# A change to a kernel

A Trainium2 kernel in raw Bass. Each change is traced through the code before it is run; then its result is given, and at the end why.

## The inputs

From the reference program:

~~~python
kernel_name = 'mk_seq_postln_d1_jaxref_r8_a663a2'
~~~

The reference program's inputs, by name, type and shape:

~~~text
L0_attn_x: float32 [1, 2048, 256]
L0_attn_Wq: float32 [256, 256]
L0_attn_Wkv_down: float32 [256, 64]
L0_attn_Wk_up: float32 [64, 256]
L0_attn_Wv_up: float32 [64, 256]
L0_ffn_gate_w: float32 [16, 256]
L0_ffn_w1: float32 [16, 176, 256]
L0_ffn_w2: float32 [16, 256, 176]
L0_ffn_w3: float32 [16, 176, 256]
L0_ffn_sw1: float32 [352, 256]
L0_ffn_sw2: float32 [256, 352]
L0_ffn_sw3: float32 [352, 256]
~~~

## The kernel

This version passes the check below. Parts that the changes do not touch are left out, as marked.

~~~python
from contextlib import ExitStack
from itertools import product
import numpy as np
import concourse.bass as bass
from concourse import mybir
F32 = mybir.dt.float32
F32R = mybir.dt.float32r
BF16 = mybir.dt.bfloat16
I32 = mybir.dt.int32
U32 = mybir.dt.uint32
ALU = mybir.AluOpType
ACT = mybir.ActivationFunctionType
AX = mybir.AxisListType
P = 128
HEADS, DH, LATENT = 16, 16, 64
NOPE = DH // 4
# ... lines 17 to 19 left out
CH = 512
TPC = CH // P
GH = 4
UNITS_PER_CHUNK = HEADS // GH
# ... lines 24 to 27 left out
PARTS = ((0, 0), (0, 1), (1, 0))
# ... lines 29 to 34 left out
TURN_BANKS = 4
LAST_MAX_BANKS = TURN_BANKS - 2
RAW_BUFS = 2
INTER = 176
EXPERTS = 16
TOP_K = 2
HALF = INTER // 2
SHARED_INTER = 2 * INTER
GROUPS = (128, 128, 96)
RING = 4
PROB_BUFS = 3
def build_program(nc, t, out):
    S, E = t["x"].shape
    NCH = S // CH
    TT = S // P
    EARLY = TT - TPC
    SLOTS = (S * TOP_K + EXPERTS * (P - 1)) // P
    NG = len(GROUPS)
    SHARED = NCH * NG
    UNITS = NCH * UNITS_PER_CHUNK
    KT = E // P
    SCALE = 1.0 / float(np.sqrt(DH))
    steps = [(u, b) for u in range(UNITS) for b in range(TPC * (u // UNITS_PER_CHUNK + 1))]
    first_step = {}
    for s, (u, b) in enumerate(steps):
        first_step.setdefault(u, s)
    first_step[UNITS] = len(steps)
# ... lines 62 to 76 left out
    NS = len(steps)
# ... lines 78 to 85 left out
    at = NS
    for u in reversed(range(UNITS)):
        at = min(at, first_step[u] - MAX_AHEAD)
        for bank in reversed(max_banks(u)):
# ... lines 90 to 95 left out
    at = NS
    for c in reversed(range(NCH)):
        for job in reversed(projection_jobs(c)):
# ... lines 99 to 106 left out
        after = last_bank_at[u] + 1 if last_bank_at[u] >= 0 else -1
# ... lines 108 to 126 left out
    LAST_C = NCH - 1
    FREE_AT = next(s for s in aux_at if ("rope", LAST_C, 7) in aux_at[s]) + 3
    TURN_AT = first_step[UNITS - 1] - 2
    UP_EACH = 5
    UP_LOAD_AT = tuple(FREE_AT + UP_EACH * q for q in range(4))
# ... lines 132 to 139 stand in the diff
        aux_at[TURN_AT + EARLY // 2 + c].append(("logit", c, 0))
        aux_at[TURN_AT + EARLY // 2 + c + 1].insert(0, ("turned", c, 0))
    CHOOSE_AT = TURN_AT + EARLY // 2 + LAST_C
# ... lines 143 to 157 left out
    for job in prologue:
# ... lines 159 to 169 left out
    for n, turn in enumerate(turns):
        bank = n % TURN_BANKS if n < first_alone else LAST_MAX_BANKS + n % 2
# ... lines 172 to 175 left out
    TOKEN, BEST, WEIGHTS, ROW = E, E + 1, E + 2, E + 4
# ... lines 177 to 179 left out
    with ExitStack() as ctx:
        def sb(name, shape, dt=F32):
            return ctx.enter_context(nc.sbuf_tensor(name, shape, dt))
        def ps(name, shape):
            return ctx.enter_context(nc.psum_tensor(name, shape, F32))
        def sem(name):
            return ctx.enter_context(nc.semaphore(name))
# ... lines 187 to 198 stand in the diff
        v_ones = lay("v_ones", late, 30720, [P, TT, HEADS, DH + 1])
        w_split = lay("w_split", early, 0, [P, 2, 2048], F32R)
        x_raw = lay("x_raw", early, 4096, [P, KT, CH])
# ... lines 202 to 204 left out
        by_cos = lay("by_cos", early, 9216, [P, 256])
        by_sin = lay("by_sin", early, 9472, [P, 256])
        roped = lay("roped", early, 9728, [P, 2, 256])
# ... lines 208 to 215 stand in the diff
        gate_raw = lay("gate_raw", early, 12792, [P, KT, EXPERTS])
        gate = lay("gate_sb", early, 12824, [P, 2, KT, EXPERTS], F32R)
        row = lay("row", early, 12888, [P, 4, TT])
        before_b = lay("before_b", early, 12952, [P, P], BF16)
# ... lines 220 to 249 stand in the diff
        mx = sb("mx", [P, 2, GH * TPC, NCH + 1])
        mx_row = sb("mx_row", [P, 2, GH * TPC])
        m_rows = sb("m_rows", [GH * TPC, 2, 2, P], F32R)
# ... lines 253 to 281 left out
        gate_ps = [banks_ps[:, 0], banks_ps[:, 1]]
        up_ps = [banks_ps[:, 2], banks_ps[:, 3]]
        y_ps = [banks_ps[:, 4], banks_ps[:, 7]]
        xt_ps = [banks_ps[:, 5], banks_ps[:, 6]]
# ... lines 286 to 306 left out
        pe_scores = sem("pe_scores")
        pe_max = sem("pe_max")
        pe_pv = sem("pe_pv")
        pe_aux = sem("pe_aux")
# ... lines 311 to 328 left out
        shared_loaded = sem("shared_loaded")
        experts_loaded = sem("experts_loaded")
# ... lines 331 to 333 left out
        pe_gate = sem("pe_gate")
        pe_up = sem("pe_up")
        pe_shared = sem("pe_shared")
        wide_silu_done = sem("wide_silu_done")
        wide_hidden_done = sem("wide_hidden_done")
        hidden_low = sem("hidden_low")
        shared_taken = sem("shared_taken")
        x1t_high = sem("x1t_high")
        x1t_low = sem("x1t_low")
        weights_high = sem("weights_high")
        weights_low = sem("weights_low")
        hidden_high = sem("hidden_high")
# ... lines 346 to 357 stand in the diff
        xt_copied = sem("xt_copied")
        pe_gu = sem("pe_gu")
# ... lines 360 to 365 left out
        results_loaded = [[sem(f"results_loaded{r}_{k}") for k in range(TOP_K)] for r in range(2)]
# ... lines 367 to 370 left out
        sums_ready = sem("sums_ready")
# ... lines 372 to 374 left out
        rows_stored = sem("rows_stored")
# ... lines 376 to 383 left out
        def pairs_of(j, j0, back=0):
# ... lines 385 to 390 left out
        def over_slots(eng, body, end):
            for j in range(LEAD):
                body(j, j % RING, j)
            with eng.Fori(0, TURNS) as turn:
                for k in range(UNROLL):
# ... lines 396 to 401 stand in the diff
            for b in range(TT // TPC):
                if b >= 2:
                    eng.wait_ge(sums_ready, 2 * (b - 1))
# ... lines 405 to 435 left out
        def _(sp):
# ... lines 437 to 461 left out
            def store_piece(c, n):
# ... lines 463 to 465 left out
                for two in range(2):
                    rows = slice(two * (P // 2), (two + 1) * (P // 2))
# ... lines 468 to 470 left out
                if is_q:
                    sp.wait_ge(kq_stored[0], 16 * 6 * (piece // 2 + 1))
                    if piece > 1:
                        sp.wait_ge(k_stacked, 16 * (piece // 2))
                    sp.dma_start(k_stack[0:STACK, 4 * m:4 * m + 4, c * CH:(c + 1) * CH].bitcast(F32),
                                 kq_dram[c, n - 1].rearrange("two copy (d j) n -> (two copy d) j n", j=GH)).then_inc(k_stacked, 16)
                    sp.wait_ge(kq_stored[1], 16 * 6 * (piece // 2 + 1))
            def load_up(q):
                if q:
                    sp.wait_ge(weights_low, q + 1)
                sp.dma_start(up_raw, t["s_up"][:, q // 2, q % 2, :]).then_inc(shared_loaded, 16)
            def clear_slots(i):
                j = i * RING
                n = min(RING, SLOTS - j)
                if i == 0:
                    sp.wait_ge(zeros_ready, 3)
                sp.dma_start(slot_x[j * P:(j + n) * P].rearrange("(i p) n -> p i n", p=P), blank[:, 0:n]).then_inc(slots_cleared, 16)
            def load_rows(c):
# ... lines 489 to 496 stand in the diff
            for s in range(-1, END):
                for job in aux_at.get(s, ()):
# ... lines 499 to 510 left out
                if FREE_AT <= s < NS:
                    sp.wait_ge(pe_scores, GH * s)
                if s in UP_LOAD_AT:
                    load_up(UP_LOAD_AT.index(s))
                if s in CLEAR_AT:
                    clear_slots(CLEAR_AT.index(s))
                if s in ROWS_AT:
# ... lines 518 to 537 stand in the diff
                    sp.wait_ge(routed, pairs_of(j, j0, RING))
                sp.dma_start(xg[:, r, :], slot_x[bass.ds(j * P, P), :]).then_inc(xg_loaded[r], 16)
            over_slots(sp, load, SLOTS)
            load_results(sp, 0)
# ... lines 542 to 548 stand in the diff
            chain = [0]
            def link(ins):
                chain[0] += 1
                ins.then_inc(pool_chain, 1)
                pool.wait_ge(pool_chain, chain[0])
            def split(hi, lo, src, done):
                link(nc.gpsimd.tensor_scalar(hi, src, 1.0, 0.0, ALU.mult, ALU.add))
                nc.gpsimd.tensor_tensor(lo, src, hi.bitcast(F32), ALU.subtract).then_inc(done, 1)
            def split_x(c):
                pool.wait_ge(x_loaded, 16 * (c + 1))
                pool.wait_ge(pe_aux, aux_no[("rope", c - 1, 7)])
# ... lines 560 to 623 left out
            pool.wait_ge(ones_ready, 16 * (NCH - 1))
# ... lines 625 to 638 left out
                    blank_slots()
            def scatter(x, i0, tiles_of):
# ... lines 641 to 647 stand in the diff
                pool.wait_ge(x1_loaded[c], 16)
            scatter(x1[0], 0, range(1))
            inverse_deviation(LAST_C)
# ... lines 651 to 653 left out
            def store(j, r, j0):
# ... lines 655 to 657 left out
                pool.indirect_dma_start(out=token_y, out_offset=bass.IndirectOffsetOnAxis(ap=dest[:, j0 % (2 * RING):j0 % (2 * RING) + 1], axis=0),
                                        in_=ys[:, r, :], in_offset=None).then_inc(ys_stored[r], 16)
# ... lines 660 to 667 left out
        def _(act):
# ... lines 669 to 721 left out
            for s in range(NS):
# ... lines 723 to 725 left out
                for h in range(GH):
# ... lines 727 to 738 left out
                    if h == 3 and s == FREE_AT:
                        act.dma_start(gate_raw, t["gate"]).then_inc(small_loaded, 16)
                        act.dma_start(consts, t["consts"]).then_inc(small_loaded, 16)
                    if h == 3 and s == FREE_AT + 8:
                        act.wait_ge(small_loaded, 32)
                        nc.scalar.activation(gate[:, 0], gate_raw, ACT.Copy).then_inc(weights_high, 1)
                    if h == 3 and s in UP_SPLIT_AT:
                        q = UP_SPLIT_AT.index(s)
# ... lines 747 to 752 stand in the diff
                    act.wait_ge(hidden_done, n - 1)
                nc.scalar.activation(silu[:, par], gate_ps[par][:, 0:INTER], ACT.Silu).then_inc(silu_done, 1)
            def shared_item(n):
                b, g = divmod(n, NG)
# ... lines 757 to 774 stand in the diff
                    exp_gates(1)
            def slot_tile(j, r, j0):
# ... lines 777 to 783 stand in the diff
            over_slots(act, slot_tile, SLOTS)
            gate_of(SLOTS - 1, (SLOTS - 1) % 2, SLOTS - 1)
            load_results(act, 1)
# ... lines 787 to 793 stand in the diff
        def _(pe):
            def bank_free(turn):
                before = turn_before[turn]
                if before in max_no:
                    pe.wait_ge(max_done, max_no[before])
                elif before:
                    wait_read(pe, before)
                return bank_of(turn)
            def projection(job):
# ... lines 803 to 815 left out
                elif kind == "rope":
# ... lines 817 to 838 left out
                    last.then_inc(pe_aux, 1)
                else:
                    aux = bank_free(job)
                    for i in range(2):
                        tok = slice((2 * n + i) * P, (2 * n + i + 1) * P)
                        for a in range(2):
# ... lines 845 to 853 stand in the diff
                for i in range(TPC):
                    last = nc.tensor.transpose(bank[:, i * EXPERTS:(i + 1) * EXPERTS], logits_t[:, i * P:(i + 1) * P],
                                               ident[0:EXPERTS, 0:EXPERTS])
# ... lines 857 to 865 left out
            def run_aux(job):
                if job[0] == "x1t":
# ... lines 868 to 874 left out
                    last.then_inc(pe_aux, 1)
                elif job[0] == "logit":
# ... lines 877 to 883 stand in the diff
                elif job[0] == "ranks":
                    pe.wait_ge(consts2_ready, 2)
                    pe.wait_ge(members_ready, 1)
                    rank_matmuls(bank_free(job), 0, EARLY).then_inc(pe_aux, 1)
                elif job[0] == "maxima":
                    pe.wait_ge(mx_ready, job[1] + 1)
                    aux = bank_free(job)
                    nc.tensor.transpose(aux[0:GH * TPC, 0:P], mx_row[:, job[1] % 2, :], ident[:]).then_inc(pe_aux, 1)
                elif job[0] == "out":
# ... lines 893 to 896 left out
                    last.then_inc(pe_aux, 1)
                else:
                    projection(job)
            def max_bank(bank):
# ... lines 901 to 904 left out
                own = kb == c
# ... lines 906 to 973 left out
            for s in range(NS + 1):
                banks, jobs = quarters(max_at[s]), quarters(aux_at[s], 2)
                for half in range(2):
# ... lines 977 to 980 left out
                    for job in jobs[half]:
                        run_aux(job)
# ... lines 983 to 1005 stand in the diff
            def turn_hidden(n, par, n0):
                pe.wait_ge(hidden_done, n + 1)
# ... lines 1008 to 1013 left out
            def down(n, par, n0, e):
# ... lines 1015 to 1017 left out
                elif n0 == 0:
                    pe.wait_ge(shared_taken, 2 * NCH)
# ... lines 1020 to 1023 left out
            def down_shared(n):
                b, g = divmod(n, NG)
                rows = GROUPS[g]
                pe.wait_ge(hidden_low, n + 1)
                if g == 0 and b:
                    pe.wait_ge(shared_taken, 2 * b)
# ... lines 1030 to 1036 stand in the diff
            def turn_last_rows():
                pe.wait_ge(x1_ready, TPC * NCH)
                wait_read(pe, ("out", UNITS - 1))
                for p in range(2):
                    for i in range(2):
                        for k in range(KT):
                            last = nc.tensor.transpose(xt_ps[p][:, (2 * i + k) * P:(2 * i + k + 1) * P],
                                                       x1[1][:, 2 * p + i, k * P:(k + 1) * P], ident[:])
# ... lines 1045 to 1051 stand in the diff
            def last_ranks():
                pe.wait_ge(members_ready, 2)
                rank_matmuls(xt_ps[0], EARLY + 1, TPC).then_inc(pe_late, 1)
            pe.wait_ge(weights_low, 5)
            for n in range(SHARED):
# ... lines 1057 to 1063 left out
                if n == 1:
                    pe.wait_ge(weights_low, 6)
                if n >= 1:
                    down_shared(n - 1)
                if n == 6:
                    last_ranks()
# ... lines 1070 to 1076 stand in the diff
            def expert_of(j):
                return pe.value_load(expert[0:1, bass.ds(j, 1)], min_val=0, max_val=EXPERTS - 1)
# ... lines 1079 to 1095 stand in the diff
                    turn_hidden(j - 1, (j0 + 1) % 2, j0 - 1)
                if j0 >= 2:
                    down(j - 2, j0 % 2, j0 - 2, bass.ds(before, 1))
# ... lines 1099 to 1103 left out
        def _(dve):
            chain = [0]
            def link(ins):
                chain[0] += 1
                ins.then_inc(dve_chain, 1)
                dve.wait_ge(dve_chain, chain[0])
# ... lines 1110 to 1137 left out
            def fold_maxima(u):
                c = u // UNITS_PER_CHUNK
                dve.wait_ge(max_done, max_no[max_banks(u)[-1]])
                if u >= 2:
                    dve.wait_ge(pe_aux, aux_no[("maxima", u - 2)])
                nc.vector.tensor_reduce(mx_row[:, u % 2, :], mx[:, u % 2, :, 0:c + 2], AX.X, ALU.max)\
                  .then_inc(mx_ready, 1)
            def read_aux(job):
                dve.wait_ge(pe_aux, aux_no[job])
                kind = job[0]
                aux = bank_of(job)
                if kind == "latent":
                    if job[1]:
                        dve.wait_ge(pe_aux, aux_no[("rope", job[1] - 1, 5)])
                        dve.wait_ge(dve_read, by_dve[("latent", job[1] - 1, 0)])
                    link(nc.vector.tensor_copy(latent_hi[LATENT:P], aux[LATENT:P]))
                    link(nc.vector.tensor_copy(latent[0:LATENT], aux[0:LATENT]))
                    nc.vector.tensor_tensor(latent[LATENT:P], aux[LATENT:P], latent_hi[LATENT:P].bitcast(F32),
# ... lines 1156 to 1165 stand in the diff
                elif kind == "logit":
                    nc.vector.tensor_copy(logits_t, aux[0:EXPERTS]).then_inc(dve_read, 1)
                elif kind == "turned":
# ... lines 1169 to 1171 left out
                elif kind == "ranks":
                    r = aux[:, 0:(EARLY + 1) * EXPERTS].rearrange("p (i e) -> p i e", e=EXPERTS)
                    link(nc.vector.tensor_copy(tiles[:, 0, :], r[:, EARLY, :]))
                    nc.vector.tensor_copy(place[:, 0:EARLY], r[:, 0:EARLY, :]).then_inc(dve_read, 1)
# ... lines 1176 to 1214 left out
            def row_variance():
                nc.vector.tensor_scalar(var_eps[:], mean_var[:, :, 1], EPS, None, ALU.add).then_inc(var_ready, 1)
            def norm_rows(c, i):
# ... lines 1218 to 1220 left out
                nc.vector.tensor_scalar(to, summed[:, i, :], mean_var[:, i, 0:1],
                                        rstd[:, i:i + 1], ALU.subtract, ALU.mult).then_inc(x1_ready, 1)
            def low_gate():
                dve.wait_ge(weights_high, 1)
                nc.vector.tensor_tensor(gate[:, 1], gate_raw, gate[:, 0].bitcast(F32), ALU.subtract).then_inc(weights_low, 1)
            def low_up(q):
# ... lines 1227 to 1236 stand in the diff
                        row_stats(i) if k else add_rows(norm_at[s - i], i)
                if s - NORM_POW in norm_at and k in (0, 2):
                    row_variance() if k else row_moments()
# ... lines 1240 to 1302 left out
            def write_slots(late):
# ... lines 1304 to 1307 left out
                rows = x1[late]
# ... lines 1309 to 1343 left out
            def experts_of():
# ... lines 1345 to 1351 left out
                nc.vector.tensor_scalar(expert[:], expert_f[:, 0, :], float(EXPERTS - 1), None, ALU.min).then_inc(experts_ready, 1)
            def low_last_rows():
# ... lines 1354 to 1362 stand in the diff
                nc.vector.tensor_copy(logits_t, xt_ps[0][0:EXPERTS]).then_inc(late_copied, 1)
            def last_softmax():
                dve.wait_ge(pe_late, 4)
# ... lines 1366 to 1375 left out
            for s in range(NS + 1):
# ... lines 1377 to 1390 left out
                if s in UP_SPLIT_AT:
                    low_up(UP_SPLIT_AT.index(s))
# ... lines 1393 to 1400 stand in the diff
                    second_choice(0)
                if s == CHOOSE_AT + 6:
# ... lines 1403 to 1418 left out
            def wide_hide(n):
                rows = GROUPS[n % NG]
                dve.wait_ge(wide_silu_done, n + 1)
# ... lines 1422 to 1445 stand in the diff
                    last_rows()
                if n == 2:
# ... lines 1448 to 1464 left out
            def route(j, n, r, j0):
                at = slice(j0 % (2 * RING), j0 % (2 * RING) + n)
                rows = xg[:, r:r + n]
                for k in range(n):
                    dve.wait_ge(xg_loaded[r + k], loads_of(j + k, j0 + k))
                for k, op in enumerate((ALU.is_equal, ALU.not_equal)):
                    nc.vector.tensor_tensor(which[:, at, k], rows[:, :, BEST], expert_f[:, 0, bass.ds(j, n)], op).then_inc(route_step, 1)
                dve.wait_ge(route_step, 2 * j + 2)
                nc.vector.tensor_tensor(part_w[:, at], which[:, at], rows[:, :, WEIGHTS:ROW], ALU.mult).then_inc(route_step, 2)
                nc.vector.scalar_tensor_tensor(out=dest[:, at], in0=which[:, at, 1], scalar=float(S), in1=rows[:, :, TOKEN],
# ... lines 1475 to 1480 stand in the diff
                dve.wait_ge(pe_y, j + 1)
                dve.wait_ge(routed, pairs_of(j, j0))
                nc.vector.tensor_scalar(ys[:, r, :], y_ps[j0 % 2][:, 0:E], weight[:, j0 % (2 * RING):j0 % (2 * RING) + 1], None, ALU.mult)\
                  .then_inc(y_taken, 1)
# ... lines 1485 to 1490 stand in the diff
                else:
                    take_shared(NCH - 1)
# ... lines 1493 to 1498 left out
            dve.wait_ge(shared_taken, 2 * NCH)
            for b in range(TT // TPC):
# ... lines 1501 to 1510 stand in the diff
                link(last)
                nc.vector.tensor_scalar(var_eps2[:, at], mean_var2[:, at, 1], EPS, None, ALU.add).then_inc(var2_ready, 1)
                nc.vector.tensor_scalar(neg_mean[:, at], mean_var2[:, at, 0], -1.0, None, ALU.mult).then_inc(var2_ready, 1)
def layout(inputs):
    a = {k.removeprefix("L0_"): np.asarray(v) for k, v in inputs.items()}
    x = a["attn_x"][0]
    S = x.shape[0]
    even, odd = list(range(NOPE, DH, 2)), list(range(NOPE + 1, DH, 2))
    own = list(range(NOPE)) + even + odd
# ... lines 1520 to 1532 left out
    s_dn = np.zeros((len(GROUPS) * P, s_up.shape[0]), np.float32)
    s_dn[:SHARED_INTER] = a["ffn_sw2"].T
    up = np.concatenate([w1, w3], axis=1).transpose(0, 2, 1)
# ... lines 1536 to 1557 left out
def kernel(**inputs):
# ... lines 1559 to 1561 left out
    S, E = arrays["x"].shape
# ... lines 1563 to 1569 left out
~~~

## The check

Each version is built for the chip and then run in the instruction-level simulator with its race detector on. The run must end, and the outputs must be finite and agree with the reference within bounds. A version can fail by a data race, a semaphore race, a deadlock, NaN or inf, wrong values, a read of memory that it has not written, or a refusal by the build. The simulator fills memory that was never written with NaN and refuses most reads of bytes that still belong to an earlier tile. The race detector takes semaphore waits and drains, with what follows from them, as order. Queue order serves between TensorE's matmuls and transposes, except in the row-tile case below; on another engine it does not order a compute instruction's write after an earlier compute instruction's read, whatever the distance. It also counts as data races, when nothing orders them, two engines on one PSUM bank and 32-partition quadrant, reads included; two matmuls from different row tiles of one tiling mode into one bank and quadrant; and two Pool instructions in which different Q7 cores both read or both write the same 16 partitions, the cores being counted from each operand's start partition. A wait on an engine's compute instruction covers its earlier compute instructions. Most reads of SBUF or PSUM bytes last written under another tensor's name are refused, padding included.

## Change 1, to the kernel above

~~~diff
--- before.py
+++ after.py
@@ -132,8 +132,11 @@
     UP_SPLIT_AT = tuple(FREE_AT + 12 + UP_EACH * q for q in range(4))
     CLEAR_AT = tuple(FREE_AT + 9 + 2 * i for i in range((SLOTS + RING - 1) // RING))
     ROWS_AT = tuple(FREE_AT + 34 + 2 * c for c in range(LAST_C))
-    EXPERT_UP_AT = tuple(first_step[UNITS - 3] + 1 + 3 * e for e in range(5)) + \
-        tuple(first_step[UNITS - 2] + 1 + 2 * e for e in range(6)) + tuple(first_step[UNITS - 1] + 1 + 2 * e for e in range(5))
+    SPLIT_ORDER = (0, 1, 12, 2, 3, 4, 13, 5, 6, 7, 14, 15, 8, 9, 10, 11)
+    ALONE = 7
+    EXPERT_UP_AT = tuple(first_step[UNITS - 3] + 3 + 5 * n for n in range(3)) + \
+        tuple(first_step[UNITS - 2] + 1 + 4 * n for n in range(4)) + tuple(first_step[UNITS - 1] + 1 + 3 * n for n in range(5))
+    ALONE_AT = tuple(first_step[UNITS - 1] + 4 + n for n in range(ALONE))
     for p in range(EARLY // 2):
         aux_at[TURN_AT + p].append(("x1t", p, 0))
     for c in range(LAST_C):
@@ -187,12 +190,12 @@
         early = (nc.sbuf_base + 31) // 32 * 32
         sb("early", [P, 13312])
         late = early + 4 * 13312
-        sb("late", [P, 35072])
-        w_raw = sb("w_raw", [P, 2048])
+        sb("late", [P, 37120])
         def words(of, at, n):
             return of[:, at:at + n]
         def lay(name, region, at, shape, dt=F32):
             return nc.alloc_sbuf_tensor_at(name, shape, dt, offset=region + 4 * at)[:]
+        w_raw = lay("w_raw", late, 35072, [P, 2048])
         k_stack = lay("k_stack", late, 0, [ROWS, HEADS // 2, S], F32R)
         q_stack = lay("q_stack", late, 16384, [ROWS, 4, GH, CH], F32R)
         probs = lay("probs", late, 24576, [P, PROB_BUFS, GH, CH])
@@ -208,8 +211,9 @@
         kq_stage = lay("kq_stage", early, 10240, [P, 2, 2, CH], F32R)
         latent = lay("latent", early, 12288, [P, CH], F32R)
         latent_hi = lay("latent_hi", early, 12800, [P, CH], F32R)
-        x1_t = [lay("x1t_first", early, 0, [P, 2, KT, LAST_C * CH], F32R), lay("x1t_last", late, 22032, [P, 2, KT, CH], F32R)]
-        x1 = [lay("x1_first", early, 6144, [P, EARLY, ROW]), lay("x1_last", late, 20992, [P, TPC, ROW])]
+        x1_t = [lay(f"x1t{c}", early, 2048 * c, [P, 2, KT, CH], F32R) for c in range(LAST_C)]
+        x1_t.append(lay("x1t_last", early, 0, [P, 2, KT, CH], F32R))
+        x1 = [lay("x1_first", early, 6144, [P, EARLY, ROW]), lay("x1_last", late, 22528, [P, TPC, ROW])]
         shared_up = lay("shared_up", early, 9264, [P, 2, KT, 2, SHARED_INTER], F32R)
         up_raw = lay("up_raw", early, 12080, [P, SHARED_INTER])
         consts = lay("consts", early, 12432, [P, 356])
@@ -220,30 +224,29 @@
         ones_b = lay("ones_b", early, 13016, [P, P], BF16)
         tiles = lay("tiles", early, 13080, [P, 12, EXPERTS])
         blank = lay("blank", early, 0, [P, RING, ROW])
-        yg = lay("yg", early, 0, [P, 2, TOP_K, TPC, E])
-        ys = lay("ys", early, 4096, [P, RING, E])
-        hidden = lay("hidden", early, 5120, [P, 2, INTER])
-        hidden_t = lay("hidden_t", early, 5472, [HALF, 2, 2, P])
-        stats2 = lay("stats2", early, 5984, [P, TT, 6])
-        mean_var2 = lay("mean_var2", early, 6080, [P, TT, 2])
-        w_up = lay("w_up_sb", late, 0, [P, EXPERTS, KT, 2 * INTER])
-        w_dn = lay("w_dn_sb", late, 11264, [HALF, EXPERTS, 2, E])
-        shared_dn = lay("shared_dn", late, 19456, [P, 2, NG, E], F32R)
-        dn_raw = lay("dn_raw", late, 20992, [P, NG, E])
-        x_tok_last = lay("x_tok_last", late, 20992, [P, TPC, E])
-        wide_silu = lay("wide_silu", late, 24576, [P, 2, CH])
-        wide_hidden = lay("wide_hidden", late, 25600, [P, 2, CH])
-        hidden_split = lay("hidden_split", late, 26624, [P, 2, 2, CH], F32R)
-        xg = lay("xg", late, 28672, [P, RING, ROW])
-        xg_t = lay("xg_t", late, 29712, [P, 2, KT, P])
-        silu = lay("silu", late, 30224, [P, 2, INTER])
-        base = lay("base", late, 30720, [P, TT, E])
-        var_eps2, rstd2, neg_mean, shift = (lay(name, late, 34816 + TT * n, [P, TT])
+        xg = lay("xg", early, 2048, [P, RING, ROW])
+        xg_t = lay("xg_t", early, 3088, [P, 2, 2, KT, P], F32R)
+        silu = lay("silu", early, 4112, [P, 2, INTER])
+        hidden = lay("hidden", early, 4464, [P, 2, INTER])
+        hidden_t = lay("hidden_t", early, 4816, [HALF, 2, 2, P])
+        ys = lay("ys", early, 0, [P, RING, E])
+        stats2 = lay("stats2", early, 1024, [P, TT, 6])
+        mean_var2 = lay("mean_var2", early, 1120, [P, TT, 2])
+        w_up_raw = lay("w_up_raw", late, 0, [P, EXPERTS, 2, KT, 2 * INTER])
+        w_up = lay("w_up_split", late, 0, [P, EXPERTS, 2, KT, 2 * INTER], F32R)
+        w_dn = lay("w_dn_sb", late, 28928, [HALF, EXPERTS, 2, E])
+        yg = lay("yg", late, 0, [P, 2, TOP_K, TPC, E])
+        x_tok_last = lay("x_tok_last", late, 22528, [P, TPC, E])
+        dn_raw = lay("dn_raw", late, 23568, [P, NG, E])
+        shared_dn = [lay("dn_high", late, 24576, [P, NG, E], F32R), lay("dn_low", late, 23568, [P, NG, E], F32R)]
+        wide = lay("wide", late, 25344, [P, 2, CH])
+        hidden_split = lay("hidden_split", late, 26368, [P, 2, 2, CH], F32R)
+        var_eps2, rstd2, neg_mean, shift = (lay(name, late, 24336 + TT * n, [P, TT])
                                             for n, name in enumerate(("var_eps2", "rstd2", "neg_mean", "shift")))
-        part_w = lay("part_w", late, 34880, [P, 2 * RING, TOP_K])
-        which = lay("which", late, 34896, [P, 2 * RING, TOP_K])
-        weight = lay("weight", late, 34912, [P, 2 * RING])
-        dest = lay("dest", late, 34920, [P, 2 * RING], I32)
+        part_w = lay("part_w", late, 24400, [P, 2 * RING, TOP_K])
+        which = lay("which", late, 24416, [P, 2 * RING, TOP_K])
+        weight = lay("weight", late, 24432, [P, 2 * RING])
+        dest = lay("dest", late, 24440, [P, 2 * RING], I32)
         ident = sb("ident", [P, P])
         ident_b = sb("ident_b", [P, P], BF16)
         mask_b = sb("mask_b", [P, P], BF16)
@@ -346,12 +349,16 @@
         pe_late = sem("pe_late")
         late_copied = sem("late_copied")
         tokens_loaded = sem("tokens_loaded")
+        up_loaded = [sem(f"up_loaded{n}") for n in range(EXPERTS)]
+        up_high = sem("up_high")
+        up_low = sem("up_low")
+        xt_low = sem("xt_low")
         shift_ready = sem("shift_ready")
         exps_ready = sem("exps_ready")
         members_ready = sem("members_ready")
         slots_ready = sem("slots_ready")
         experts_ready = sem("experts_ready")
-        scattered = sem("scattered")
+        scattered = [sem(f"scattered{c}") for c in range(NCH)]
         xg_loaded = [sem(f"xg_loaded{r}") for r in range(RING)]
         ys_stored = [sem(f"ys_stored{r}") for r in range(RING)]
         pe_xt = sem("pe_xt")
@@ -396,6 +403,8 @@
                     body(turn * UNROLL + (LEAD + k), (LEAD + k) % RING, LEAD + k)
             for j in range(LOOP_END, end):
                 body(j, j % RING, j)
+        def sum_of(b):
+            return x1[1][:, :, 0:E] if b == LAST_C else x1[0][:, b * TPC:(b + 1) * TPC, 0:E]
         def load_results(eng, k):
             for r in range(RING):
                 eng.wait_ge(ys_stored[r], 16 * ((SLOTS - 1 - r) // RING + 1))
@@ -489,8 +498,9 @@
                 sp.wait_ge(x1_stored, 16 * (c + 1))
                 sp.dma_start(x1[0][:, c * TPC:(c + 1) * TPC, 0:E],
                              x1_dram[c * CH:(c + 1) * CH].rearrange("(p i) n -> p i n", p=P)).then_inc(x1_loaded[c], 16)
-            def load_expert_up(e):
-                sp.dma_start(w_up[:, e], t["w_up"][:, e]).then_inc(experts_loaded, 16)
+            def load_expert_up(n):
+                e = SPLIT_ORDER[n]
+                sp.dma_start(w_up_raw[:, e, 0], t["w_up"][:, e]).then_inc(up_loaded[n], 16)
             def load_expert_down(e0, e1):
                 sp.dma_start(w_dn[:, e0:e1], t["w_dn"][:, e0:e1]).then_inc(experts_loaded, 16)
             load_chunk(1)
@@ -518,20 +528,17 @@
                     load_rows(ROWS_AT.index(s))
                 if s in EXPERT_UP_AT:
                     load_expert_up(EXPERT_UP_AT.index(s))
-                if s == first_step[UNITS - 2] + 10:
-                    load_expert_down(10, 13)
-                if s == first_step[UNITS - 2] + 12:
-                    load_expert_down(13, EXPERTS)
-                if s == first_step[UNITS - 1]:
-                    sp.dma_start(dn_raw, t["s_dn"]).then_inc(shared_loaded, 16)
-                if s == first_step[UNITS - 1] + 11:
-                    load_expert_down(0, 2)
-            sp.wait_ge(weights_low, 6)
+            sp.wait_ge(pe_scores, GH * NS)
+            sp.dma_start(dn_raw, t["s_dn"]).then_inc(shared_loaded, 16)
             sp.dma_start(x_tok[LAST_C], t["x"][LAST_C * CH:, :].rearrange("(i p) n -> p i n", p=P)).then_inc(tokens_loaded, 16)
-            sp.wait_ge(pe_scores, GH * NS)
-            load_expert_down(2, 6)
-            load_expert_down(6, 10)
-            sp.wait_ge(scattered, 16 * TOP_K * TT)
+            for n in range(4):
+                sp.wait_ge(pe_gate, 2 * n + 1)
+                load_expert_up(EXPERTS - 4 + n)
+                load_expert_down(3 * n, 3 * n + 3)
+            sp.wait_ge(experts_ready, 1)
+            load_expert_down(12, EXPERTS)
+            for c in range(NCH):
+                sp.wait_ge(scattered[c], 16 * TOP_K * TPC)
             def load(j, r, j0):
                 if j0 >= RING:
                     sp.wait_ge(pe_xt, j + (1 - RING))
@@ -542,7 +549,7 @@
             for b in range(TT // TPC):
                 sp.wait_ge(rows_ready, b + 1)
                 sp.dma_start(out[b * CH:(b + 1) * CH].rearrange("(i p) n -> p i n", p=P),
-                             base[:, b * TPC:(b + 1) * TPC]).then_inc(rows_stored, 16)
+                             sum_of(b)).then_inc(rows_stored, 16)
             sp.wait_ge(rows_stored, 16 * (TT // TPC))
         @block.gpsimd
         def _(pool):
@@ -641,7 +648,7 @@
                 for i in tiles_of:
                     for k in range(TOP_K):
                         pool.indirect_dma_start(out=slot_x, out_offset=bass.IndirectOffsetOnAxis(ap=slot[:, k, i0 + i:i0 + i + 1], axis=0),
-                                                in_=x[:, i, :], in_offset=None).then_inc(scattered, 16)
+                                                in_=x[:, i, :], in_offset=None).then_inc(scattered[(i0 + i) // TPC], 16)
             pool.wait_ge(slots_ready, 1)
             pool.wait_ge(slots_cleared, 16 * ((SLOTS + RING - 1) // RING))
             for c in range(LAST_C):
@@ -747,6 +754,8 @@
                         act.wait_ge(shared_loaded, 16 * (q + 1))
                         nc.scalar.activation(shared_up[:, 0, q // 2, q % 2, :], up_raw, ACT.Copy).then_inc(weights_high, 1)
             copy_output(UNITS - 1)
+            act.wait_ge(shared_loaded, 16 * 5)
+            nc.scalar.activation(shared_dn[0], dn_raw, ACT.Copy).then_inc(weights_high, 1)
             def gate_of(n, par, n0):
                 act.wait_ge(pe_gu, n + 1)
                 if n0 >= 2:
@@ -757,18 +766,23 @@
                 rows = GROUPS[g]
                 act.wait_ge(pe_gate, n + 1)
                 if n >= 2:
-                    act.wait_ge(wide_hidden_done, n - 1)
-                nc.scalar.activation(wide_silu[0:rows, n % 2], gate_ps[n % 2][0:rows], ACT.Silu).then_inc(wide_silu_done, 1)
+                    act.wait_ge(hidden_low, n - 1)
+                nc.scalar.activation(wide[0:rows, n % 2], gate_ps[n % 2][0:rows], ACT.Silu).then_inc(wide_silu_done, 1)
                 act.wait_ge(wide_hidden_done, n + 1)
                 if n >= 2:
                     act.wait_ge(pe_shared, n - 1)
-                nc.scalar.activation(hidden_split[0:rows, n % 2, 0], wide_hidden[0:rows, n % 2], ACT.Copy).then_inc(hidden_high, 1)
+                nc.scalar.activation(hidden_split[0:rows, n % 2, 0], wide[0:rows, n % 2], ACT.Copy).then_inc(hidden_high, 1)
             for n in range(SHARED):
                 shared_item(n)
+                if ALONE + n < EXPERTS:
+                    e = SPLIT_ORDER[ALONE + n]
+                    act.wait_ge(up_loaded[ALONE + n], 16)
+                    act.wait_ge(up_high, ALONE + n)
+                    nc.scalar.activation(w_up[:, e, 1], w_up_raw[:, e, 0], ACT.Copy).then_inc(up_high, 1)
                 if n == 2:
                     for p in range(2):
                         act.wait_ge(pe_late, p + 1)
-                        nc.scalar.activation(x1_t[1][:, 0, :, 2 * p * P:2 * (p + 1) * P].rearrange("p k (i n) -> p k i n", i=2),
+                        nc.scalar.activation(x1_t[LAST_C][:, 0, :, 2 * p * P:2 * (p + 1) * P].rearrange("p k (i n) -> p k i n", i=2),
                                              xt_ps[p].rearrange("p (i k n) -> p k i n", i=2, k=KT), ACT.Copy)\
                           .then_inc(x1t_high, 1)
                 if n == 4:
@@ -777,7 +791,7 @@
                 act.wait_ge(pe_xt, j + 1)
                 if j0 >= 2:
                     act.wait_ge(pe_gu, j - 1)
-                nc.scalar.activation(xg_t[:, j0 % 2], xt_ps[j0 % 2][:, 0:E].rearrange("p (k n) -> p k n", k=KT), ACT.Copy)\
+                nc.scalar.activation(xg_t[:, j0 % 2, 0], xt_ps[j0 % 2][:, 0:E].rearrange("p (k n) -> p k n", k=KT), ACT.Copy)\
                   .then_inc(xt_copied, 1)
                 if j0:
                     gate_of(j - 1, (j0 + 1) % 2, j0 - 1)
@@ -787,7 +801,7 @@
             for b in range(TT // TPC):
                 act.wait_ge(shift2_ready, b + 1)
                 for i in range(b * TPC, (b + 1) * TPC):
-                    last = nc.scalar.activation(base[:, i, :], base[:, i, :], ACT.Identity, bias=shift[:, i:i + 1],
+                    last = nc.scalar.activation(sum_of(b)[:, i % TPC, :], sum_of(b)[:, i % TPC, :], ACT.Identity, bias=shift[:, i:i + 1],
                                                 scale=rstd2[:, i:i + 1])
                 last.then_inc(rows_ready, 1)
         @block.tensor
@@ -845,9 +859,9 @@
                             last = nc.tensor.matmul(aux[:, 256 * i:256 * i + 256], latent[:, tok], wv[:, a, :],
                                                     start=(a == 0), stop=(a == 1))
                     last.then_inc(pe_aux, 1)
-            def logit_matmuls(bank, x_of, tok):
+            def logit_matmuls(bank, x_of):
                 for n, (k, (a, g)) in enumerate(product(range(KT), PARTS)):
-                    last = nc.tensor.matmul(bank[0:EXPERTS], gate[:, g, k, :], x_of[:, a, k, tok],
+                    last = nc.tensor.matmul(bank[0:EXPERTS], gate[:, g, k, :], x_of[:, a, k, :],
                                             start=(n == 0), stop=(n == 3 * KT - 1))
                 return last
             def turn_logits(bank):
@@ -877,7 +891,7 @@
                     c = job[1]
                     pe.wait_ge(weights_low, 1)
                     wait_read(pe, ("x1t", 2 * c + 1, 0))
-                    logit_matmuls(bank_free(job), x1_t[0], slice(c * CH, (c + 1) * CH)).then_inc(pe_aux, 1)
+                    logit_matmuls(bank_free(job), x1_t[c]).then_inc(pe_aux, 1)
                 elif job[0] == "turned":
                     wait_read(pe, ("logit", job[1], 0))
                     turn_logits(bank_free(job)).then_inc(pe_aux, 1)
@@ -983,23 +997,22 @@
                     if half and s % 2 == 0 and 2 <= s <= NS:
                         values(s - 2)
                         values(s - 1)
-            def up(n, par, n0, x_of, e):
+            def up(n, par, n0, e):
                 if n0 >= 2:
                     pe.wait_ge(hidden_done, n - 1)
-                for k in range(KT):
-                    last = nc.tensor.matmul(gate_ps[par][:, 0:2 * INTER], x_of(k), w_up[:, e, k, :],
-                                            start=(k == 0), stop=(k == KT - 1))
+                for m, (k, (a, w)) in enumerate(product(range(KT), PARTS)):
+                    last = nc.tensor.matmul(gate_ps[par][:, 0:2 * INTER], xg_t[:, par, a, k, :], w_up[:, e, 1 - w, k, :],
+                                            start=(m == 0), stop=(m == 3 * KT - 1))
                 last.then_inc(pe_gu, 1)
             def up_shared(n):
                 b, g = divmod(n, NG)
                 rows, at = GROUPS[g], g * P
-                x_of, tok = (x1_t[1], slice(0, CH)) if b == LAST_C else (x1_t[0], slice(b * CH, (b + 1) * CH))
                 if n >= 2:
                     pe.wait_ge(wide_hidden_done, n - 1)
                 for half, bank, done in ((0, gate_ps, pe_gate), (1, up_ps, pe_up)):
                     for m, (k, (a, w)) in enumerate(product(range(KT), PARTS)):
                         last = nc.tensor.matmul(bank[n % 2][0:rows], shared_up[:, w, k, half, at:at + rows],
-                                                x_of[:, a, k, tok], start=(m == 0), stop=(m == 3 * KT - 1))
+                                                x1_t[b][:, a, k, :], start=(m == 0), stop=(m == 3 * KT - 1))
                     last.then_inc(done, 1)
                     if n == 0 and half == 0:
                         run_aux(("out", UNITS - 1))
@@ -1030,7 +1043,7 @@
                 for i in range(TPC):
                     for m, (a, w) in enumerate(PARTS):
                         last = nc.tensor.matmul(y_ps[i // 2][:, i % 2 * E:(i % 2 + 1) * E],
-                                                hidden_split[0:rows, n % 2, a, i * P:(i + 1) * P], shared_dn[0:rows, w, g, :],
+                                                hidden_split[0:rows, n % 2, a, i * P:(i + 1) * P], shared_dn[w][0:rows, g, :],
                                                 start=(g == 0 and m == 0 and i % 2 == 0), stop=(g == NG - 1 and m == 2),
                                                 skip_group_check=True)
                 last.then_inc(pe_shared, 1)
@@ -1045,7 +1058,7 @@
                     last.then_inc(pe_late, 1)
             def last_logits():
                 pe.wait_ge(x1t_low, 2)
-                logit_matmuls(xt_ps[0], x1_t[1], slice(0, CH)).then_inc(pe_late, 1)
+                logit_matmuls(xt_ps[0], x1_t[LAST_C]).then_inc(pe_late, 1)
             def turn_last_logits():
                 pe.wait_ge(late_copied, 1)
                 turn_logits(xt_ps[1]).then_inc(pe_late, 1)
@@ -1070,7 +1083,7 @@
             def turn_rows(j, r, par, j0):
                 pe.wait_ge(xg_loaded[r], loads_of(j, j0))
                 if j0 >= 2:
-                    pe.wait_ge(xt_copied, j - 1)
+                    pe.wait_ge(xt_low, j - 1)
                 for k in range(KT):
                     last = nc.tensor.transpose(xt_ps[par][:, k * P:(k + 1) * P], xg[:, r, k * P:(k + 1) * P], ident[:])
                 last.then_inc(pe_xt, 1)
@@ -1079,17 +1092,18 @@
             def slot_tile(j, r, j0):
                 if j0 == 0:
                     pe.wait_ge(experts_ready, 1)
-                    pe.wait_ge(experts_loaded, 16 * (EXPERTS + 5))
+                    pe.wait_ge(experts_loaded, 16 * 5)
+                    pe.wait_ge(up_low, EXPERTS)
                     pe.wait_ge(slots_ready, 2)
                     turn_rows(0, 0, 0, 0)
                 own = expert_of(j)
                 before = expert_of(j - 2) if j0 >= 2 else None
                 if j0 + 1 < SLOTS:
                     turn_rows(j + 1, (r + 1) % RING, (j0 + 1) % 2, j0 + 1)
-                pe.wait_ge(xt_copied, j + 1)
+                pe.wait_ge(xt_low, j + 1)
                 if j0 == 0:
                     pe.wait_ge(wide_hidden_done, SHARED)
-                up(j, j0 % 2, j0, lambda k: xg_t[:, j0 % 2, k, :], bass.ds(own, 1))
+                up(j, j0 % 2, j0, bass.ds(own, 1))
                 if j0 == 0:
                     down_shared(SHARED - 1)
                 else:
@@ -1156,10 +1170,10 @@
                                             ALU.subtract).then_inc(dve_read, 1)
                 elif kind == "x1t":
                     p = job[1]
-                    tok = slice(2 * p * P, 2 * (p + 1) * P)
+                    tok = slice(2 * (p % 2) * P, 2 * (p % 2 + 1) * P)
                     if p == 0:
                         dve.wait_ge(slots_cleared, 16 * ((SLOTS + RING - 1) // RING))
-                    hi, lo = (x1_t[0][:, n, :, tok].rearrange("p k (i n) -> p k i n", i=2) for n in range(2))
+                    hi, lo = (x1_t[p // 2][:, n, :, tok].rearrange("p k (i n) -> p k i n", i=2) for n in range(2))
                     src = aux.rearrange("p (i k n) -> p k i n", i=2, k=KT)
                     link(nc.vector.tensor_copy(hi, src))
                     nc.vector.tensor_tensor(lo, src, hi.bitcast(F32), ALU.subtract).then_inc(dve_read, 1)
@@ -1227,10 +1241,16 @@
                 dve.wait_ge(weights_high, q + 2)
                 nc.vector.tensor_tensor(shared_up[:, 1, q // 2, q % 2, :], up_raw, shared_up[:, 0, q // 2, q % 2, :].bitcast(F32),
                                         ALU.subtract).then_inc(weights_low, 1)
-            def split_down():
-                dve.wait_ge(shared_loaded, 16 * 5)
-                link(nc.vector.tensor_copy(shared_dn[:, 0], dn_raw))
-                nc.vector.tensor_tensor(shared_dn[:, 1], dn_raw, shared_dn[:, 0].bitcast(F32), ALU.subtract).then_inc(weights_low, 1)
+            def low_down():
+                dve.wait_ge(weights_high, 6)
+                nc.vector.tensor_tensor(shared_dn[1], dn_raw, shared_dn[0].bitcast(F32), ALU.subtract).then_inc(weights_low, 1)
+            def low_expert(n):
+                e = SPLIT_ORDER[n]
+                if n < ALONE:
+                    dve.wait_ge(up_loaded[n], 16)
+                    nc.vector.tensor_copy(w_up[:, e, 1], w_up_raw[:, e, 0]).then_inc(up_high, 1)
+                dve.wait_ge(up_high, n + 1)
+                nc.vector.tensor_tensor(w_up[:, e, 0], w_up_raw[:, e, 0], w_up[:, e, 1].bitcast(F32), ALU.subtract).then_inc(up_low, 1)
             def norm_part(s, k):
                 for i in range(TPC):
                     if s - i in norm_at and k in (0, 2):
@@ -1354,9 +1374,9 @@
                 for p in range(2):
                     tok = slice(2 * p * P, 2 * (p + 1) * P)
                     dve.wait_ge(x1t_high, p + 1)
-                    nc.vector.tensor_tensor(x1_t[1][:, 1, :, tok].rearrange("p k (i n) -> p k i n", i=2),
+                    nc.vector.tensor_tensor(x1_t[LAST_C][:, 1, :, tok].rearrange("p k (i n) -> p k i n", i=2),
                                             xt_ps[p].rearrange("p (i k n) -> p k i n", i=2, k=KT),
-                                            x1_t[1][:, 0, :, tok].bitcast(F32).rearrange("p k (i n) -> p k i n", i=2),
+                                            x1_t[LAST_C][:, 0, :, tok].bitcast(F32).rearrange("p k (i n) -> p k i n", i=2),
                                             ALU.subtract).then_inc(x1t_low, 1)
             def copy_last_logits():
                 dve.wait_ge(pe_late, 3)
@@ -1393,8 +1413,8 @@
                 if s == CHOOSE_AT:
                     wait_read(dve, ("turned", LAST_C - 1, 0))
                     softmax(0)
-                if s == CHOOSE_AT + 1:
-                    split_down()
+                if s in ALONE_AT:
+                    low_expert(ALONE_AT.index(s))
                 if s == CHOOSE_AT + 2:
                     scale_probs(0)
                     first_choice(0)
@@ -1422,24 +1442,27 @@
                 dve.wait_ge(pe_up, n + 1)
                 if n >= 2:
                     dve.wait_ge(hidden_high, n - 1)
-                nc.vector.tensor_tensor(wide_hidden[0:rows, n % 2], wide_silu[0:rows, n % 2], up_ps[n % 2][0:rows], ALU.mult)\
+                nc.vector.tensor_tensor(wide[0:rows, n % 2], wide[0:rows, n % 2], up_ps[n % 2][0:rows], ALU.mult)\
                   .then_inc(wide_hidden_done, 1)
             def split_hidden(n):
                 rows = GROUPS[n % NG]
                 dve.wait_ge(hidden_high, n + 1)
-                nc.vector.tensor_tensor(hidden_split[0:rows, n % 2, 1], wide_hidden[0:rows, n % 2],
+                nc.vector.tensor_tensor(hidden_split[0:rows, n % 2, 1], wide[0:rows, n % 2],
                                         hidden_split[0:rows, n % 2, 0].bitcast(F32), ALU.subtract).then_inc(hidden_low, 1)
             def take_shared(b):
                 dve.wait_ge(pe_shared, NG * (b + 1))
-                x, i0 = (x1[1], 0) if b == LAST_C else (x1[0], b * TPC)
+                dve.wait_ge(scattered[b], 16 * TOP_K * TPC)
                 for two in range(2):
-                    nc.vector.tensor_tensor(base[:, b * TPC + 2 * two:b * TPC + 2 * two + 2, :], x[:, i0 + 2 * two:i0 + 2 * two + 2, 0:E],
-                                            y_ps[two].rearrange("p (i n) -> p i n", i=2), ALU.add).then_inc(shared_taken, 1)
+                    rows = sum_of(b)[:, 2 * two:2 * two + 2]
+                    nc.vector.tensor_tensor(rows, rows, y_ps[two].rearrange("p (i n) -> p i n", i=2), ALU.add).then_inc(shared_taken, 1)
+            low_down()
             for n in range(SHARED):
                 wide_hide(n)
                 if n == 3:
                     room_left()
                 split_hidden(n)
+                if ALONE + n < EXPERTS:
+                    low_expert(ALONE + n)
                 if n == 0:
                     last_moments()
                 if n == 1:
@@ -1475,6 +1498,10 @@
                                                op0=ALU.mult, op1=ALU.add).then_inc(routed, 2)
                 dve.wait_ge(route_step, 2 * j + 4)
                 nc.vector.tensor_tensor(weight[:, at], part_w[:, at, 0], part_w[:, at, 1], ALU.add).then_inc(routed, 2)
+            def low_rows(j, par):
+                dve.wait_ge(xt_copied, j + 1)
+                nc.vector.tensor_tensor(xg_t[:, par, 1], xt_ps[par][:, 0:E].rearrange("p (k n) -> p k n", k=KT),
+                                        xg_t[:, par, 0].bitcast(F32), ALU.subtract).then_inc(xt_low, 1)
             def take(j, r, j0):
                 if j0 >= RING:
                     dve.wait_ge(ys_stored[r], loads_of(j, j0) - 16)
@@ -1485,6 +1512,10 @@
             def slot_tile(j, r, j0):
                 if j0 % 2 == 0:
                     route(j, min(2, SLOTS - j0), r, j0)
+                if j0 == 0:
+                    low_rows(0, 0)
+                if j0 + 1 < SLOTS:
+                    low_rows(j + 1, (j0 + 1) % 2)
                 hide(j, j0 % 2, j0)
                 if j0:
                     copy_hidden(j - 1, (j0 + 1) % 2, j0 - 1)
@@ -1501,10 +1532,10 @@
                 at = slice(b * TPC, (b + 1) * TPC)
                 for k in range(TOP_K):
                     dve.wait_ge(results_loaded[b % 2][k], 16 * (b // 2 + 1))
-                    nc.vector.tensor_tensor(base[:, at, :], base[:, at, :], yg[:, b % 2, k], ALU.add).then_inc(sums_ready, 1)
+                    nc.vector.tensor_tensor(sum_of(b), sum_of(b), yg[:, b % 2, k], ALU.add).then_inc(sums_ready, 1)
                     dve.wait_ge(sums_ready, 2 * b + k + 1)
                 for i in range(b * TPC, (b + 1) * TPC):
-                    last = nc.vector.bn_stats(stats2[:, i, :], base[:, i, :])
+                    last = nc.vector.bn_stats(stats2[:, i, :], sum_of(b)[:, i % TPC, :])
                 link(last)
                 for i in range(b * TPC, (b + 1) * TPC):
                     last = nc.vector.bn_aggr(mean_var2[:, i, :], stats2[:, i, :])
~~~

### Trace

1. Hunks in order.
   - Schedule: `SPLIT_ORDER`, `ALONE`, a new `EXPERT_UP_AT` (3+4+5 loads) and `ALONE_AT`.
   - Layout: `late` grows by 2048 words and takes in `w_raw`. `x1_t` becomes four tiles, with the last one over the first. `xg`, `xg_t`, `silu`, `hidden`, `hidden_t` and `ys` go to `early`; `yg`, `w_up`, `w_dn`, `shared_dn`, `wide` and `hidden_split` move within `late`. `base` becomes `sum_of(b)`, which is x1 itself.
   - Semaphores: `up_loaded[16]`, `up_high`, `up_low`, `xt_low`, `scattered[NCH]`.
   - SP: new load places. Pool: per-chunk `scattered`. ACT: high halves. PE: `up` in three F32R parts. DVE: low halves and in-place sums.

2. Sizes. `v_ones` runs from 30720 to `w_raw` at 35072, so TT·16·17 = 4352 and TT=16. Then S=2048, NCH=4, E=256, KT=2, EARLY=12, SHARED=12, SLOTS=6128//128=47. `late` holds 35072+2048=37120 words, and the separate `w_raw` is gone, so the total is unchanged. `w_up` takes 16·1408=22528 words. `w_dn` takes 28928+8192=37120, an exact fit. `x1_last` is 22528–23568, `dn_raw` 23568–24336, the small tensors 24336–24448, `dn_high` 24576–25344, `wide` to 26368, `hidden_split` to 28416. Nothing live at the same time overlaps here.

3. Do expert loads hit live K or Q? The old loads stayed below word 4096 in unit 13, below 8192 in unit 14 and below 12288 in unit 15, with Q slices of 2048 words from 16384. Unit 12+i therefore owns K words 4096i to 4096i+4096 and Q slice i.
   - Unit 13 loads experts 0, 1 (to 2816) and 12 (16896–18304), inside what unit 12 freed.
   - Unit 14 loads 2, 3, 4 (to 7040) and 13 (to 19712), below 8192 and 20480.
   - Unit 15 loads 5, 6, 7 (to 11264), 14 and 15 (to 22528).
   - Experts 8–11 follow `sp.wait_ge(pe_scores, GH * NS)`.
   Inside the loop, `sp.wait_ge(pe_scores, GH * s)` covers the scores of the previous unit. Every placement fits.

4. `w_dn` lies over probs and `v_ones`, which PE still reads after the last scores. The first down load waits for `pe_gate` 1. That matmul follows all `values` in PE program order, and the Trainium skill's TensorE page states that matmuls complete in that order. Down loads number 4+1=5, matching `16 * 5`.

5. Expert split. `low_expert(0..6)` waits `up_loaded[n]`, copies high to half 1 (`up_high` n+1), waits for that, then writes half 0 over the raw words. ACT takes 7..15 at shared n=0..8 after `up_high` 7+n, so the two incrementing engines are ordered. `up_low` reaches 16. PE reads both halves under `w_up_split`, the last writer's name. `1 - w` maps w=0 to half 1, the high part, so the three products are correct. Each operand pair is F32R, and 352 columns fit one bank.

6. Can the loads deadlock? Experts 8–11 wait `pe_gate` 1, 3, 5, 7. ACT needs them at n=5..8. Gate 7 is item 6, which needs only `wide_hidden_done` 5. No cycle forms.

7. `dn_raw`: SP loads it after the scores. ACT waits `shared_loaded` 80 and raises `weights_high` to 1+4+1=6, and `low_down` waits for 6. `weights_low` becomes 6, as PE wants at n=1. `dn_high` sits on probs buffer 0. ACT reaches it after `copy_output(UNITS - 1)`, whose body is left out but which copies the result of the last value matmuls.

8. `x1t_last` over `x1t0`: does ACT's write at n=2 race with `up_shared(2)`? `shared_item(2)` waited `wide_hidden_done` 3, and DVE reached that after `pe_up` 3. Both halves of item 2 are finished, so chunk 0's tile is dead.

9. `wide` in place: ACT rewrites buffer n%2 after `hidden_low` n-1, which is `split_hidden(n-2)`. DVE's product waits for `wide_silu_done`. Ordered.

10. In-place shared sums. `take_shared(b)` overwrites rows that Pool scatters. It waits `scattered[b]` for 16·2·4=128, exactly the eight DMAs of that chunk. Could this hang at b=0? Pool needs `slots_ready` 1, then `inverse_deviation(LAST_C)`. The last chunk's rows on DVE already depend on that Pool code, so `slots_ready` 1 comes before them. Pool lines 651–653 are left out; no printed line makes the early scatters depend on `take_shared`. For b=3, `route(0)` has already waited for an xg load that follows all scatters. PE's transposes of x1 precede `pe_shared`, so those reads are also finished.

11. `early` in the slot phase. `xg` 2048–3088 lies on `x1t1`, last read by item 5; SP has passed `pe_gate` 7. `xg_t` 3088–4112, `silu`, `hidden` and `hidden_t` (to 5328) are written only after `pe_xt` or `pe_gu`, behind item 11. `ys` and `stats2` lie on `x1t_last`, and their writes follow `pe_y`. `x1_first` starts at 6144.

12. Slot handshake. At j=0 DVE does low 0 and low 1. PE turns rows 0 and 1, then waits `xt_low` 1. ACT copies both without needing `pe_gu`. At middle j, `turn_rows(j+1)` waits `xt_low` j, done in DVE's trip j-2. `up(j)` needs `xt_low` j+1, from trip j-1. `low_rows(j+1)` needs ACT's copy, which waits `pe_gu` j, and `up(j-1)` is already issued. At j=46 the guard skips low 47. No cycle. ACT and DVE reads of one xt bank are ordered by `xt_copied`. ACT's overwrite of the high half follows `pe_xt`, which follows `xt_low`.

13. Final sums: `yg` over experts 0–2 is loaded after all `ys_stored`. Both adds are separated by `sums_ready` waits, and `bn_stats` follows the second. `x1[...,0:E]` gives [128,4,256] with stride 260, legal for DVE, ACT and the output DMA. `w_raw` as a laid tensor in words 35072–37120 is overwritten only by the down load behind `experts_ready`.

14. The semaphore count grows by 22; the full total cannot be formed, but the printed names leave room. The riskiest access is the in-place `take_shared`, closed by `dve.wait_ge(scattered[b], 16 * TOP_K * TPC)`. Next is `x1t_last` over `x1t0`, closed by `act.wait_ge(wide_hidden_done, n + 1)`. No fault was found in the printed lines; the forecast is a pass, with some risk left in the omitted ones.

Verdict before the run: it passes the check (chance of passing: 82 in 100).

### Result

The version passed the check. It also gave the right result on a Trainium2 chip.

## Why change 1 passed

A near version failed with a semaphore race:

~~~text
SemaphoreRace: DVE (I-11511) waits for semaphore $187 scattered >= 128, which can be met by Pool (I-1147) (incremented it to 16), Pool (I-1150) (incremented it to 32), Pool (I-1155) (incremented it to 48), Pool (I-1158) (incremented it to 64), Pool (I-1161) (incremented it to 80), Pool (I-1164) (incremented it to 96), Pool (I-1167) (incremented it to 112), Pool (I-1170) (incremented it to 128) and also by Pool (I-1197) (incremented it to 272), Pool (I-1200) (incremented it to 288), Pool (I-1203) (incremented it to 304), Pool (I-1206) (incremented it to 320), Pool (I-1209) (incremented it to 336), Pool (I-1212) (incremented it to 352), Pool (I-1215) (incremented it to 368), Pool (I-1218) (inc [cut]
~~~

From that version to this one:

~~~diff
--- before.py
+++ after.py
@@ -359,5 +359,5 @@
         slots_ready = sem("slots_ready")
         experts_ready = sem("experts_ready")
-        scattered = sem("scattered")
+        scattered = [sem(f"scattered{c}") for c in range(NCH)]
         xg_loaded = [sem(f"xg_loaded{r}") for r in range(RING)]
         ys_stored = [sem(f"ys_stored{r}") for r in range(RING)]
@@ -538,5 +538,6 @@
             sp.wait_ge(experts_ready, 1)
             load_expert_down(12, EXPERTS)
-            sp.wait_ge(scattered, 16 * TOP_K * TT)
+            for c in range(NCH):
+                sp.wait_ge(scattered[c], 16 * TOP_K * TPC)
             def load(j, r, j0):
                 if j0 >= RING:
@@ -648,5 +649,5 @@
                     for k in range(TOP_K):
                         pool.indirect_dma_start(out=slot_x, out_offset=bass.IndirectOffsetOnAxis(ap=slot[:, k, i0 + i:i0 + i + 1], axis=0),
-                                                in_=x[:, i, :], in_offset=None).then_inc(scattered, 16)
+                                                in_=x[:, i, :], in_offset=None).then_inc(scattered[(i0 + i) // TPC], 16)
             pool.wait_ge(slots_ready, 1)
             pool.wait_ge(slots_cleared, 16 * ((SLOTS + RING - 1) // RING))
@@ -1451,5 +1452,5 @@
             def take_shared(b):
                 dve.wait_ge(pe_shared, NG * (b + 1))
-                dve.wait_ge(scattered, 16 * TOP_K * TPC * (b + 1))
+                dve.wait_ge(scattered[b], 16 * TOP_K * TPC)
                 for two in range(2):
                     rows = sum_of(b)[:, 2 * two:2 * two + 2]
~~~

The riskiest place is the in-place sum: `take_shared(b)` overwrites rows that Pool's indirect DMAs still send to `slot_x`. It waits `dve.wait_ge(scattered[b], 16 * TOP_K * TPC)`, 16·2·4 = 128. Pool raises `scattered[(i0 + i) // TPC]`, so only that chunk's eight DMAs can bring the semaphore to 128, and all eight must have completed.

The near version used one `scattered` for 32 DMAs, and `16 * TOP_K * TPC * (b + 1)` gives 128 for b=0. Its message names that wait. Eight Pool DMAs take the count to 16 through 128, but DMAs that raised it to 272 (the seventeenth) and beyond could also meet the wait. The printed list skips 144 to 256 and is cut; the reason for the skip is not shown.

The deciding rule is in the message, and the Trainium skill's DMA page agrees: SDMA engines finish independently, so DMAs in flight on one semaphore can fill each other's count. On a chip, chunk 0's rows could then be changed before a scatter had read them (not run). The old SP wait for 16·2·16 = 512 was sound, because it needed every increment. It is now four waits for 128.

The trace in hindsight. The forecast was right. Step 10 decided it: it tied `scattered[b]` at 128 to exactly that chunk's eight DMAs. Step 1 misreports the layout: `yg` does not move within `late` but from `early` to `late`, `w_up` keeps its start at word 0 of `late` and only grows, and `hidden`, `hidden_t` and `ys` were already in `early`. Step 6 is false in "which needs only `wide_hidden_done` 5": in PE program order item 6 also stands behind `weights_low` 6, `hidden_low` 5 through `down_shared(4)`, and `shared_taken` 2 through `down_shared(3)`, and that last one needs `scattered[0]`. No cycle follows, since experts 8 to 11 are first needed at n=5 to 8. Step 3 inferred K and Q ownership from the old load places, step 7 leaned on the left-out body of `copy_output`, step 10 on the left-out Pool lines, and step 14 guessed the semaphore total. The passing run settles these doubts for the check.

To carry over. When a change makes a sum overwrite the source of DMAs in flight, check that the wait counts the DMAs reading those bytes, and that each increment it does not count is ordered after the wait or after the increments it counts. A partial count on a semaphore shared with later DMAs that are ordered after neither does not show that the earlier ones are done.
